# Two-layer relational graph convolution on one core: on-device tile/window schedule, ring-buffered row gathers, one-hot scatter matmuls, residual and layer norm

A Trainium2 kernel in raw Bass, reviewed for correctness before it was run.

## The reference

~~~python
import numpy as np
import jax
import jax.numpy as jnp
def _softmax(x, axis=-1):
    return jax.nn.softmax(x, axis=axis)
def _gelu(x):
    return jax.nn.gelu(x, approximate=True)
def _silu(x):
    return jax.nn.silu(x)
def _sigmoid(x):
    return jax.nn.sigmoid(x)
def _layernorm(x, axis=-1, eps=1e-05):
    m = jnp.mean(x, axis=axis, keepdims=True)
    v = jnp.var(x, axis=axis, keepdims=True)
    return (x - m) / jnp.sqrt(v + eps)
def _scatter_add(tgt, idx, src, axis=0):
    return tgt.at[idx].add(src)
def _segment_sum(src, seg, n):
    return jax.ops.segment_sum(src, seg, n)
kernel_name = 'mk_gnn_resnorm_d1_gnn_r8_859a8e'
def setup_inputs(seed: int=0):
    np.random.seed(seed)
    _w = jnp.asarray
    def _rec_inputs():
        import jax
        import jax.numpy as jnp
        _gk = jax.random.key(seed)
        x = -0.0003713 + 1 * jax.random.normal(jax.random.fold_in(_gk, 1), (12500, 128), jnp.float32)
        src = jax.random.randint(jax.random.fold_in(_gk, 2), (200000,), 0, 12500, jnp.int32)
        dst = jax.random.randint(jax.random.fold_in(_gk, 3), (200000,), 0, 12500, jnp.int32)
        _o = jnp.argsort(dst, stable=True)
        src = src[_o]
        dst = dst[_o]
        edge_type_8 = jax.random.randint(jax.random.fold_in(_gk, 12), (200000,), 0, 8, jnp.int32)
        return (x, src, dst, edge_type_8)
    x, src, dst, edge_type_8 = _rec_inputs()
    def _L0_gnn_setup():
        import jax, jax.numpy as jnp
        import numpy as np
        N_NODES = 12500
        N_EDGES = 200000
        HIDDEN = 128
        N_REL = 8
        N_BASES = 8
        N_LAYERS = 2
        def _rgcn_conv(x, src, dst, et, basis, comp, root, bias):
            W = jnp.einsum('rb,bio->rio', comp, basis)
            xw = jnp.einsum('ni,rio->nro', x, W)
            msgs = xw[src, et]
            seg = dst * N_REL + et
            summed = jax.ops.segment_sum(msgs, seg, num_segments=N_NODES * N_REL)
            cnt = jax.ops.segment_sum(jnp.ones((msgs.shape[0],), x.dtype), seg, num_segments=N_NODES * N_REL)
            mean = summed / jnp.maximum(cnt, 1.0)[:, None]
            agg = mean.reshape(N_NODES, N_REL, HIDDEN).sum(axis=1)
            return agg + x @ root + bias
        key = jax.random.key(seed)
        ks = jax.random.split(key, 8)
        x = jax.random.normal(ks[0], (N_NODES, HIDDEN), dtype=jnp.float32)
        edge_index = jax.random.randint(ks[1], (2, N_EDGES), 0, N_NODES, dtype=jnp.int64)
        edge_type = jax.random.randint(ks[2], (N_EDGES,), 0, N_REL, dtype=jnp.int64)
        s = 1.0 / np.sqrt(HIDDEN)
        basis = jax.random.normal(ks[3], (N_LAYERS, N_BASES, HIDDEN, HIDDEN), dtype=jnp.float32) * s
        comp = jax.random.normal(ks[4], (N_LAYERS, N_REL, N_BASES), dtype=jnp.float32) * (1.0 / np.sqrt(N_BASES))
        root = jax.random.normal(ks[5], (N_LAYERS, HIDDEN, HIDDEN), dtype=jnp.float32) * s
        bias = jnp.zeros((N_LAYERS, HIDDEN), dtype=jnp.float32)
        return {'x': x, 'edge_index': edge_index, 'edge_type': edge_type, 'basis': basis, 'comp': comp, 'root': root, 'bias': bias}
    _L0_gnn_all = _L0_gnn_setup()
    _L0_gnn_in = {k: v for k, v in _L0_gnn_all.items() if k in ('basis', 'comp', 'root', 'bias')}
    del _L0_gnn_all
    return {'x': x, 'src': src, 'dst': dst, 'edge_type_8': edge_type_8, 'L0_gnn_basis': _L0_gnn_in['basis'], 'L0_gnn_comp': _L0_gnn_in['comp'], 'L0_gnn_root': _L0_gnn_in['root'], 'L0_gnn_bias': _L0_gnn_in['bias']}
def reference(x, src, dst, edge_type_8, L0_gnn_basis, L0_gnn_comp, L0_gnn_root, L0_gnn_bias):
    import jax
    import jax.numpy as jnp
    def _L0_gnn_ref(x, edge_index, edge_type, basis, comp, root, bias):
        import jax, jax.numpy as jnp
        import numpy as np
        N_NODES = 12500
        N_EDGES = 200000
        HIDDEN = 128
        N_REL = 8
        N_BASES = 8
        N_LAYERS = 2
        def _rgcn_conv(x, src, dst, et, basis, comp, root, bias):
            W = jnp.einsum('rb,bio->rio', comp, basis)
            xw = jnp.einsum('ni,rio->nro', x, W)
            msgs = xw[src, et]
            seg = dst * N_REL + et
            summed = jax.ops.segment_sum(msgs, seg, num_segments=N_NODES * N_REL)
            cnt = jax.ops.segment_sum(jnp.ones((msgs.shape[0],), x.dtype), seg, num_segments=N_NODES * N_REL)
            mean = summed / jnp.maximum(cnt, 1.0)[:, None]
            agg = mean.reshape(N_NODES, N_REL, HIDDEN).sum(axis=1)
            return agg + x @ root + bias
        src, dst = (edge_index[0], edge_index[1])
        h = x
        for l in range(N_LAYERS):
            h_new = _rgcn_conv(h, src, dst, edge_type, basis[l], comp[l], root[l], bias[l])
            h_new = jax.nn.relu(h_new)
            h = h_new + h
        return h
    edge_index = jnp.stack([src, dst])
    x = _layernorm(x + _L0_gnn_ref(x, edge_index, edge_type_8, L0_gnn_basis, L0_gnn_comp, L0_gnn_root, L0_gnn_bias), axis=-1)
    return x
_drawn_inputs = setup_inputs
def setup_inputs(seed=0):
    import zlib
    import numpy as np
    out = dict(_drawn_inputs(seed))
    spreads = {'L0_gnn_bias': (0.0, 0.1)}
    factors = {}
    for name, (base, spread) in spreads.items():
        noise = np.random.default_rng([zlib.crc32(name.encode()), seed]).standard_normal(out[name].shape)
        drawn = base * np.exp(spread * noise) if base else spread * noise
        out[name] = jnp.asarray(drawn.astype(out[name].dtype))
    for name, factor in factors.items():
        out[name] = (out[name] * factor).astype(out[name].dtype)
    return out
~~~

## The kernel

A first version; none has passed the check yet.

The kernel keeps node features transposed in SBUF and walks the dst-sorted edges in 128-edge tiles, paired with 16-node windows by a schedule computed on the device. Source rows are gathered into a 96-slot ring, scaled by one over the per-relation count and scattered by a one-hot matmul into 128 (relation, node) columns. They are then projected with the eight combined relation weights and added to `aggT`, which starts as root product plus bias. After layer 0 the rows go to `h1_rows` for the next gathers, and after layer 1 the residual sum is normalised and stored.

~~~python
import numpy as np
import concourse.bass as bass
from concourse import mybir
from concourse.alu_op_type import AluOpType as ALU
from contextlib import ExitStack
F32 = mybir.dt.float32
I32 = mybir.dt.int32
ACT = mybir.ActivationFunctionType
P = 128
EPS = 1e-5
def build(nc, x, srcT, src_tail, dst, et, basis, comp, root, bias, out):
    N, H = x.shape
    E = dst.shape[0]
    LAYERS, RELS, BASES = comp.shape
    TILES = -(-E // P)
    FULL = E // P
    WIN = P // RELS
    WINDOWS = -(-N // WIN)
    BATCH = 8
    BATCHES = -(-(TILES + WINDOWS - 1) // BATCH)
    GROUPS = -(-BATCHES * BATCH // P)
    RING = 96
    HALF = RING // 2
    FLIGHT = 16
    LAG = RING - FLIGHT
    ROUNDS = TILES // RING
    REST = TILES - ROUNDS * RING
    assert REST <= HALF and ROUNDS >= 4
    ROWS = 125
    COLS = E // ROWS
    BLK = COLS // 64
    assert ROWS * COLS == E and COLS % 64 == 0 and E % 64 == 0
    TROWS = -(-TILES // P)
    TLAST = TILES - (TROWS - 1) * P
    CH = 512
    CHUNKS = -(-N // CH)
    SPAN = 8
    assert SPAN * P >= P + WINDOWS
    BIG = 100000.0
    def width(c):
        return min(CH, N - c * CH)
    def parts(c):
        return [(k, min(P, width(c) - k)) for k in range(0, width(c), P)]
    pairs = nc.dram_tensor("pairs", (TILES, 2 * P), F32).ap()
    h1_rows = nc.dram_tensor("h1_rows", (N, H), F32).ap()
    step_tile = nc.dram_tensor("step_tile", (GROUPS * P, 2), I32).ap()
    step_col = nc.dram_tensor("step_col", (GROUPS * P, 1), I32).ap()
    OFF0 = 15
    tile_step = nc.dram_tensor("tile_step", (16 + TROWS * P, 1), I32).ap()
    with ExitStack() as ctx:
        def sb(name, shape, dt=F32):
            return ctx.enter_context(nc.sbuf_tensor(name, shape, dt))
        def sem(name):
            return ctx.enter_context(nc.semaphore(name))
        hT = sb("hT", [P, N])
        aggT = sb("aggT", [P, (WINDOWS + 1) * WIN])
        ring = sb("ring", [P, RING * P])
        relnorm = sb("relnorm", [P, 2, GROUPS * P])
        W = sb("W", [P, LAYERS, RELS * H])
        onehot = sb("onehot", [P, 2 * BATCH, P])
        S = sb("S", [P, 2, BATCH * P])
        rows = sb("rows", [P, 2 * BATCH, P])
        iota = rows[:, 0:SPAN, :].rearrange("p k c -> p (k c)")
        seg_order = sb("seg_order", [P, P])
        ident = sb("ident", [P, P])
        ones = sb("ones", [P, P])
        part = sb("part", [P, 1])
        step_no = sb("step_no", [P, GROUPS])
        tile_base = sb("tile_base", [P, TROWS])
        rootW = sb("rootW", [P, LAYERS, H])
        biasT = sb("biasT", [P, LAYERS])
        compB = sb("compB", [P, LAYERS * RELS * BASES])
        idx = sb("idx", [P, 2, HALF], I32)
        idx_rest = sb("idx_rest", [P, REST], I32)
        sched_i = sb("sched_i", [TROWS, P], I32)
        before = sb("before", [TROWS, TROWS])
        carry = sb("carry", [TROWS, 1])
        offT = sb("offT", [P, TROWS])
        one_dd = sb("one_dd", [P, TROWS, 2])
        found = sb("found", [P, GROUPS, 2])
        tmpg = sb("tmpg", [P, 3, GROUPS])
        win128 = sb("win128", [P, GROUPS])
        idxg = sb("idxg", [P, GROUPS], I32)
        stile = sb("stile", [P, GROUPS, 2], I32)
        scol = sb("scol", [P, GROUPS], I32)
        pair_in = sb("pair_in", [P, 2, 2, 2, 64])
        rel_in = sb("rel_in", [P, 2, 2, P])
        pad_pair = sb("pad_pair", [1, 2, 64])
        first_last = sb("first_last", [P, 4])
        ends = sb("ends", [P, 2 * RELS])
        bounds = sb("bounds", [P, 4 * RELS])
        init = sb("init", [P, 2 * RELS])
        stats = sb("stats", [P, 2, 4, 6])
        moments = sb("moments", [P, 2, 4, 2])
        rstd = sb("rstd", [P, 2, 3, 4])
        epsc = sb("epsc", [P, 1])
        bank = [ctx.enter_context(nc.psum_tensor(f"bank{i}", [P, 512], F32)) for i in range(8)]
        a = 0
        def carve(n):
            nonlocal a
            v = aggT[0:ROWS, a:a + n]
            a += n
            return v
        dst_f = carve(COLS + 2)
        et_f = carve(COLS)
        keep = carve(COLS + 1)
        pair_f = carve(2 * COLS)
        count = carve(COLS)
        mine = carve(COLS)
        dst_i, et_i = dst_f.bitcast(I32), et_f.bitcast(I32)
        total = dst_f[:, 0:COLS]
        pair_v = pair_f.rearrange("p (b t k) -> p b t k", t=2, k=64)
        key = pair_v[:, :, 0, :]
        tile_nodes = aggT[0:TROWS, a:a + 2 * P].bitcast(I32).rearrange("p (k j) -> p k j", k=2)
        tile_win = aggT[0:TROWS, a + 2 * P:a + 4 * P].rearrange("p (k j) -> p k j", k=2)
        sched = aggT[0:TROWS, a + 4 * P:a + 8 * P].rearrange("p (k j) -> p k j", k=4)
        assert a + 8 * P <= aggT.shape[1]
        spare = relnorm[:, :, :].rearrange("p t s -> p (t s)")
        MASKS = 12
        mask = hT[:, 0:MASKS * SPAN * P].rearrange("p (b s) -> p b s", b=MASKS)
        diag = spare[:, 0:8 * P].rearrange("p (k c) -> p k c", c=P)
        at = 8 * P
        boundT = spare[0:RELS, at:at + 4 * P].rearrange("p (k c) -> p k c", k=4)
        runT = spare[0:RELS, at + 4 * P:at + 8 * P].rearrange("p (k c) -> p k c", k=4)
        assert at + 8 * P <= 2 * GROUPS * P
        basis_sb = onehot[:, :, :].rearrange("p (l b) o -> p l b o", l=LAYERS)
        x_in = S[:, :, :].rearrange("p a (b c) -> p (a b) c", b=2)
        rows_out = x_in
        final_x = onehot[:, :, :].rearrange("p (a b) o -> p a (b o)", a=4)
        iota_done, const_done = sem("iota_done"), sem("const_done")
        cleared = sem("cleared")
        tiles_in, edges_in, weights_in, rest_in = sem("tiles_in"), sem("edges_in"), sem("weights_in"), sem("rest_in")
        x_loaded = [sem(f"x_loaded{k}") for k in range(4)]
        x_turned, x_kept = sem("x_turned"), sem("x_kept")
        diag_made, diag_used, w_summed, w_kept = sem("diag_made"), sem("diag_used"), sem("w_summed"), sem("w_kept")
        dve_step = sem("dve_step")
        to_pe, from_pe = sem("sched_to_pe"), sem("sched_from_pe")
        mask_made, mask_used = sem("mask_made"), sem("mask_used")
        sched_ready, tables_out = sem("sched_ready"), sem("tables_out")
        bounds_to_pe, bounds_from_pe = sem("bounds_to_pe"), sem("bounds_from_pe")
        pairs_ready, pairs_out = sem("pairs_ready"), sem("pairs_out")
        pair_got = [sem(f"pair_got{k}") for k in range(2)]
        rel_made, table_turned, table_kept = sem("rel_made"), sem("table_turned"), sem("table_kept")
        h1_made, h1_turned, h1_kept = sem("h1_made"), sem("h1_turned"), sem("h1_kept")
        h1_out = [sem(f"h1_out{k}") for k in range(4)]
        h2_made, h2_turned, v_made, ln_ready, ln_done = (sem("h2_made"), sem("h2_turned"), sem("v_made"),
                                                         sem("ln_ready"), sem("ln_done"))
        var_ready, std_ready = sem("var_ready"), sem("std_ready")
        x_again = [sem(f"x_again{k}") for k in range(4)]
        out_done = [sem(f"out_done{k}") for k in range(4)]
        class Layer:
            def __init__(self, n):
                self.n = n
                self.got = [sem(f"got{k}_{n}") for k in range(FLIGHT)]
                self.idx_in = [sem(f"idx_in{k}_{n}") for k in range(2)]
                self.landed = sem(f"landed_{n}")
                self.root_made = sem(f"root_made_{n}")
                self.agg_ready = sem(f"agg_ready_{n}")
                self.onehots = sem(f"onehots_{n}")
                self.weighted = sem(f"weighted_{n}")
                self.scattered = sem(f"scattered_{n}")
                self.s_kept = sem(f"s_kept_{n}")
                self.projected = sem(f"projected_{n}")
                self.added = sem(f"added_{n}")
        layers = [Layer(n) for n in range(LAYERS)]
        def move_rows(eng, dram, sbuf, c, to_dram, done):
            whole = width(c) // P * P
            for lo, n, w in ((0, P, whole), (whole, width(c) - whole, width(c) - whole)):
                if w:
                    d = dram[c * CH + lo:c * CH + lo + w, :].rearrange("(t p) f -> p t f", p=n)
                    s = sbuf[0:n, lo:lo + w // n * H].rearrange("p (t f) -> p t f", f=H)
                    eng.dma_start(*((d, s) if to_dram else (s, d))).then_inc(done, 16)
        def store_rows(eng, dram, sbuf, c, done):
            move_rows(eng, dram, sbuf, c, True, done)
        def moves(c):
            return (width(c) >= P) + (width(c) % P > 0)
        def stores(k, upto=CHUNKS):
            return sum(moves(c) for c in range(k, upto, 4))
        def keep_w(act, q):
            act.wait_ge(w_summed, q + 1)
            nc.scalar.activation(W[:, q // 2, q % 2 * 512:(q % 2 + 1) * 512], bank[4 + q % 2][:], ACT.Copy).then_inc(w_kept, 1)
        def over_batches(eng, body):
            for b in range(4):
                body(b, b, b >= 2)
            turns = BATCHES // 4
            with eng.Fori(1, turns) as i:
                for u in range(4):
                    body(i * 4 + u, u, True)
            for b in range(turns * 4, BATCHES):
                body(b, b % 4, True)
        def norm(dve, v, c, link):
            q, x_v = c % 2, final_x[:, c % 4]
            dve.wait_ge(h2_turned, c + 1)
            dve.wait_ge(x_again[c % 4], 16 * stores(c % 4, c + 1))
            if c >= 2:
                dve.wait_ge(ln_done, c - 1)
            for k, n in parts(c):
                last = v.tensor_tensor(x_v[0:n, k:k + H], x_v[0:n, k:k + H], bank[q][0:n, k:k + H], ALU.add)
            last.then_inc(v_made, 1)
            dve.wait_ge(v_made, c + 1)
            for i, (k, n) in enumerate(parts(c)):
                if n < P:
                    link(v.memset(moments[:, q, i, :], 1.0))
                link(v.bn_stats(stats[0:n, q, i, :], x_v[0:n, k:k + H]))
            for i, (k, n) in enumerate(parts(c)):
                ins = v.bn_aggr(moments[0:n, q, i, :], stats[0:n, q, i, :])
            m = len(parts(c))
            link(ins)
            dve.sem_inc(var_ready, 1)
            dve.wait_ge(std_ready, c + 1)
            link(v.reciprocal(rstd[:, q, 1, 0:m], rstd[:, q, 0, 0:m]))
            link(v.scalar_tensor_tensor(rstd[:, q, 2, 0:m], moments[:, q, 0:m, 0], -1.0, rstd[:, q, 1, 0:m],
                                        ALU.mult, ALU.mult))
            dve.sem_inc(ln_ready, 1)
        block = ctx.enter_context(nc.Block())
        @block.gpsimd
        def _(pool):
            g = nc.gpsimd
            g.memset(idx_rest[:], 0)
            g.memset(ones[:], 1.0)
            g.iota(part[:], pattern=[[0, 1]], base=0, channel_multiplier=1, allow_small_or_imprecise_dtypes=True)
            g.iota(iota, pattern=[[1, SPAN * P]], base=0, channel_multiplier=0, allow_small_or_imprecise_dtypes=True)
            g.iota(seg_order[:].rearrange("p (r n) -> p r n", r=RELS), pattern=[[1, RELS], [RELS, WIN]], base=0,
                   channel_multiplier=0, allow_small_or_imprecise_dtypes=True)
            g.iota(step_no[:], pattern=[[P, GROUPS]], base=0, channel_multiplier=1, allow_small_or_imprecise_dtypes=True)
            g.iota(tile_base[:], pattern=[[P, TROWS]], base=0, channel_multiplier=0, allow_small_or_imprecise_dtypes=True)
            g.drain().then_inc(iota_done, 1)
            def gather(L, table, slot, index):
                g.indirect_dma_start(out=ring[:, slot * P:(slot + 1) * P], out_offset=None, in_=table,
                                     in_offset=bass.IndirectOffsetOnAxis(ap=index, axis=0)
                                     ).then_inc(L.got[slot % FLIGHT], 16)
            def turn(L, table, t):
                for slot in range(RING):
                    if slot % HALF == 0:
                        pool.wait_ge(L.idx_in[slot // HALF], 16 * (t + 1))
                        pool.nop(nofuse=True)
                    if isinstance(t, int) and t == 0:
                        if slot >= FLIGHT:
                            pool.wait_ge(L.landed, slot - FLIGHT + 1)
                    else:
                        pool.wait_ge(L.landed, t * RING + (slot - FLIGHT + 1))
                        pool.nop(nofuse=True)
                    gather(L, table, slot, idx[:, slot // HALF, slot % HALF:slot % HALF + 1])
            for L, table in zip(layers, (x, h1_rows)):
                if L.n == 1:
                    for k in range(4):
                        pool.wait_ge(h1_out[k], 16 * stores(k))
                turn(L, table, 0)
                if L.n == 0:
                    pool.wait_ge(sched_ready, 1)
                    pool.wait_ge(pairs_out, 32)
                    for k in range(GROUPS):
                        if k >= 2:
                            pool.wait_ge(rel_made, k - 1)
                        g.indirect_dma_start(out=pair_in[:, k % 2].rearrange("p b t k -> p (b t k)"), out_offset=None,
                                             in_=pairs, in_offset=bass.IndirectOffsetOnAxis(ap=idxg[:, k:k + 1], axis=0)
                                             ).then_inc(pair_got[k % 2], 16)
                with pool.Fori(1, ROUNDS) as t:
                    turn(L, table, t)
                pool.wait_ge(rest_in, 32)
                for slot in range(REST):
                    pool.wait_ge(L.landed, ROUNDS * RING + slot - FLIGHT + 1)
                    gather(L, table, slot, idx_rest[:, slot:slot + 1])
        @block.sync
        def _(sp):
            def load_idx(L, chunk, k):
                sp.dma_start(idx[:, k], srcT[:, bass.ds(chunk * HALF, HALF)]).then_inc(L.idx_in[k], 16)
            load_idx(layers[0], 0, 0)
            load_idx(layers[0], 1, 1)
            sp.wait_ge(cleared, 1)
            with nc.allow_non_contiguous_dma(reason="one element of each tile of edges"):
                def nodes_at(first, rows, cols, to):
                    span = dst[first:first + rows * cols * P].rearrange("(t j k) -> t j k", j=cols, k=P)
                    sp.dma_start(to, span[:, :, 0]).then_inc(tiles_in, 16)
                t = TROWS - 1
                nodes_at(0, t, P, tile_nodes[0:t, 0, :])
                nodes_at(t * P * P, 1, TLAST - 1, tile_nodes[t:t + 1, 0, 0:TLAST - 1])
                sp.dma_start(tile_nodes[t:t + 1, 0, TLAST - 1:TLAST],
                             dst[(TILES - 1) * P:(TILES - 1) * P + 1].rearrange("(a b) -> a b", a=1)).then_inc(tiles_in, 16)
                nodes_at(P - 1, 1, P - 1, tile_nodes[0:1, 1, 1:P])
                nodes_at(P * P - 1, t - 1, P, tile_nodes[1:t, 1, :])
                nodes_at(t * P * P - 1, 1, TLAST - 1, tile_nodes[t:t + 1, 1, 0:TLAST - 1])
                sp.dma_start(tile_nodes[t:t + 1, 1, TLAST - 1:TLAST],
                             dst[(TILES - 1) * P - 1:(TILES - 1) * P].rearrange("(a b) -> a b", a=1)).then_inc(tiles_in, 16)
                sp.wait_ge(cleared, 2)
                sp.dma_start(dst_i[:, 1:COLS + 1], dst.rearrange("(p c) -> p c", c=COLS)).then_inc(edges_in, 16)
                sp.dma_start(dst_i[1:ROWS, 0:1], dst[COLS - 1:E - 1].rearrange("(p c) -> p c", c=COLS)[:, 0:1]
                             ).then_inc(edges_in, 16)
                sp.dma_start(dst_i[0:ROWS - 1, COLS + 1:COLS + 2], dst[COLS:E].rearrange("(p c) -> p c", c=COLS)[:, 0:1]
                             ).then_inc(edges_in, 16)
                sp.dma_start(et_i, et.rearrange("(p c) -> p c", c=COLS)).then_inc(edges_in, 16)
                sp.wait_ge(iota_done, 1)
                sp.dma_start(idx_rest[:, 0:REST - 1], srcT[:, ROUNDS * RING:FULL]).then_inc(rest_in, 16)
                sp.dma_start(idx_rest[0:E - FULL * P, REST - 1:REST], src_tail.rearrange("(p a) -> p a", a=1)
                             ).then_inc(rest_in, 16)
            def pass_on(L, i, n, free):
                if free:
                    _, done = nc.values_load_multi_w_load_instructions(
                        tile_step[bass.ds(i - LAG + 16, FLIGHT), :].rearrange("k a -> a k"),
                        engines=[mybir.EngineType.SP], min_val=1, max_val=GROUPS * P)
                up_to = i + FLIGHT if isinstance(i, int) else sp.snap(i + FLIGHT)
                for k in range(n):
                    if free:
                        sp.wait_ge(L.weighted, done[k])
                    sp.wait_ge(L.got[k], up_to)
                    sp.sem_inc(L.landed, 1)
            def turn(L, t, reload=(True, True), first=False):
                for half in range(2):
                    for k in range(HALF // FLIGHT):
                        at = half * HALF + k * FLIGHT
                        if first and at == LAG:
                            sp.wait_ge(tables_out, 48)
                        pass_on(L, t * RING + at, FLIGHT, not first or at >= LAG)
                    if reload[half]:
                        load_idx(L, 2 * t + 2 + half, half)
            for L in layers:
                turn(L, 0, first=True)
                with sp.Fori(1, ROUNDS - 1) as t:
                    turn(L, t)
                turn(L, ROUNDS - 1, reload=(False, False))
                for i in range(0, REST, FLIGHT):
                    pass_on(L, ROUNDS * RING + i, min(FLIGHT, REST - i), True)
                if L.n == 0:
                    load_idx(layers[1], 0, 0)
                    load_idx(layers[1], 1, 1)
                    for c in range(CHUNKS):
                        sp.wait_ge(h1_kept, c + 1)
                        store_rows(sp, h1_rows, rows_out[:, c % 4], c, h1_out[c % 4])
            for c in range(CHUNKS):
                sp.wait_ge(ln_done, c + 1)
                store_rows(sp, out, rows_out[:, c % 4], c, out_done[c % 4])
            for k in range(4):
                sp.wait_ge(out_done[k], 16 * stores(k))
        @block.scalar
        def _(act):
            s = nc.scalar
            for c in range(4):
                move_rows(act, x, x_in[:, c], c, False, x_loaded[c])
            act.dma_start(basis_sb, basis.rearrange("l b i o -> i l b o")).then_inc(weights_in, 16)
            act.dma_start(rootW[:], root.rearrange("l i o -> i l o")).then_inc(weights_in, 16)
            act.dma_start(compB[:], comp.rearrange("l r b -> (l r b)").rearrange("(a n) -> a n", a=1)
                          .to_broadcast([P, LAYERS * RELS * BASES])).then_inc(weights_in, 16)
            with nc.allow_non_contiguous_dma(reason="bias by feature"):
                act.dma_start(biasT[:], bias.rearrange("l o -> o l")).then_inc(weights_in, 16)
            for c in range(CHUNKS):
                act.wait_ge(x_turned, c + 1)
                s.activation(hT[:, c * CH:c * CH + width(c)], bank[c % 2][:, 0:width(c)], ACT.Copy).then_inc(x_kept, 1)
                if c + 4 < CHUNKS:
                    move_rows(act, x, x_in[:, c % 4], c + 4, False, x_loaded[c % 4])
            act.wait_ge(sched_ready, 1)
            with nc.allow_non_contiguous_dma(reason="tables by step"):
                act.dma_start(tile_step[OFF0:OFF0 + TROWS * P, :].rearrange("(t j) a -> t (j a)", j=P), sched_i[:]
                              ).then_inc(tables_out, 16)
                act.dma_start(step_tile.rearrange("(g p) c -> p g c", p=P), stile[:]).then_inc(tables_out, 16)
                act.dma_start(step_col.rearrange("(g p) a -> p (g a)", p=P), scol[:]).then_inc(tables_out, 16)
            act.wait_ge(weights_in, 64)
            for n in range(LAYERS * RELS * BASES):
                if n >= 8:
                    act.wait_ge(diag_used, n - 7)
                s.activation(diag[:, n % 8], ident[:], ACT.Copy, scale=compB[:, n:n + 1]).then_inc(diag_made, 1)
                if n % 32 == 31 and n >= 63:
                    keep_w(act, n // 32 - 1)
            keep_w(act, LAYERS * 2 - 1)
            act.wait_ge(pairs_ready, 1)
            flat = pairs.rearrange("t k -> (t k)")
            act.dma_start(flat[0:2 * E].rearrange("(p c) -> p c", p=ROWS), pair_f).then_inc(pairs_out, 16)
            act.dma_start(flat[2 * E:TILES * 2 * P].rearrange("(a c) -> a c", a=1), pad_pair[:].rearrange("a t k -> a (t k)")
                          ).then_inc(pairs_out, 16)
            for k in range(GROUPS):
                act.wait_ge(table_turned, k + 1)
                s.activation(relnorm[:, :, k * P:(k + 1) * P], bank[6 + k % 2][:, 0:2 * P].rearrange("p (t s) -> p t s", t=2),
                             ACT.Copy).then_inc(table_kept, 1)
            def keep_half(L, b, u, half):
                act.wait_ge(L.scattered, b * BATCH + (half + 1) * BATCH // 2)
                if half == 0 and (not isinstance(b, int) or b >= 2):
                    act.wait_ge(L.projected, b - 1)
                s.activation(S[:, u % 2, half * 512:(half + 1) * 512], bank[2 * (u % 2) + half][:], ACT.Copy
                             ).then_inc(L.s_kept, 1)
            def weigh_batch(L, b, u, late):
                _, v = nc.values_load_multi_w_load_instructions(
                    step_tile[bass.ds(b * BATCH, BATCH), :].rearrange("(a s) c -> a (s c)", a=1),
                    engines=[mybir.EngineType.Activation], min_val=0, max_val=(RING - 1) * P)
                for k in range(BATCH):
                    act.wait_ge(L.landed, v[2 * k])
                    act.nop(nofuse=True)
                    if late:
                        act.wait_ge(L.scattered, (b - 2) * BATCH + k + 1)
                    s.activation(rows[:, u % 2 * BATCH + k, :], ring[:, bass.ds(v[2 * k + 1], P)], ACT.Copy,
                                 scale=relnorm[:, 1, bass.ds(b * BATCH + k, 1)]).then_inc(L.weighted, 1)
                    if k % 4 == 3 and (not isinstance(b, int) or b >= 1):
                        keep_half(L, b - 1, (u + 3) % 4, k // 4)
            for L in layers:
                act.wait_ge(pairs_out if L.n == 0 else h1_made, 32 if L.n == 0 else CHUNKS)
                act.wait_ge(tables_out, 48)
                for c in range(CHUNKS):
                    act.wait_ge(L.root_made, c + 1)
                    s.activation(aggT[:, c * CH:c * CH + width(c)], bank[c % 2][:, 0:width(c)], ACT.Identity,
                                 bias=biasT[:, L.n:L.n + 1]).then_inc(L.agg_ready, 1)
                over_batches(act, lambda b, u, late: weigh_batch(L, b, u, late))
                for half in range(2):
                    keep_half(L, BATCHES - 1, (BATCHES - 1) % 4, half)
                if L.n == 0:
                    for c in range(CHUNKS):
                        act.wait_ge(h1_turned, c + 1)
                        if c >= 4:
                            act.wait_ge(h1_out[c % 4], 16 * stores(c % 4, c))
                        for k, n in parts(c):
                            last = s.activation(rows_out[0:n, c % 4, k:k + H], bank[c % 2][0:n, k:k + H], ACT.Copy)
                        last.then_inc(h1_kept, 1)
            for c in range(4):
                move_rows(act, x, final_x[:, c], c, False, x_again[c])
            for c in range(CHUNKS):
                np_ = len(parts(c))
                act.wait_ge(var_ready, c + 1)
                s.activation(rstd[:, c % 2, 0, 0:np_], moments[:, c % 2, 0:np_, 1], ACT.Sqrt, bias=epsc[:]).then_inc(std_ready, 1)
                act.wait_ge(ln_ready, c + 1)
                if c >= 4:
                    act.wait_ge(out_done[c % 4], 16 * stores(c % 4, c))
                for i, (k, n) in enumerate(parts(c)):
                    last = s.activation(rows_out[0:n, c % 4, k:k + H], final_x[0:n, c % 4, k:k + H], ACT.Identity,
                                        bias=rstd[0:n, c % 2, 2, i:i + 1], scale=rstd[0:n, c % 2, 1, i:i + 1])
                last.then_inc(ln_done, 1)
                if c + 4 < CHUNKS:
                    act.wait_ge(ln_done, c + 1)
                    move_rows(act, x, final_x[:, c % 4], c + 4, False, x_again[c % 4])
        @block.tensor
        def _(pe):
            t = nc.tensor
            pe.wait_ge(const_done, 1)
            pe.wait_ge(to_pe, 1)
            t.matmul(bank[2][0:TROWS, 0:1], before[:], sched[:, 1, P - 1:P], start=True, stop=True).then_inc(from_pe, 1)
            pe.wait_ge(to_pe, 2)
            t.transpose(bank[2][:, 0:TROWS], sched[:, 2, :], ident[0:TROWS, 0:TROWS])
            t.transpose(bank[2][:, TROWS:2 * TROWS], sched[:, 0, :], ident[0:TROWS, 0:TROWS]).then_inc(from_pe, 1)
            pe.wait_ge(iota_done, 1)
            for k in range(GROUPS):
                if k < TROWS:
                    pe.wait_ge(mask_made, k + 1)
                for i in range(min(k + 1, TROWS)):
                    m = mask[:, i % MASKS, (k - i) * P:(k - i + 1) * P] if k - i < SPAN else ones[:]
                    last = t.matmul(bank[3][:, 2 * k:2 * k + 2], m, one_dd[:, i, :], start=(i == 0),
                                    stop=(i == min(k, TROWS - 1)))
                last.then_inc(mask_used, 1)
            for c in range(CHUNKS):
                pe.wait_ge(x_loaded[c % 4], 16 * stores(c % 4, c + 1))
                if c >= 2:
                    pe.wait_ge(x_kept, c - 1)
                for k, n in parts(c):
                    last = t.transpose(bank[c % 2][:, k:k + n], x_in[0:n, c % 4, k:k + H], ident[0:n, 0:n])
                last.then_inc(x_turned, 1)
            pe.wait_ge(bounds_to_pe, 1)
            for k in range(4):
                last = t.transpose(bank[2][0:RELS, k * P:k * P + ROWS], bounds[0:ROWS, k * RELS:(k + 1) * RELS],
                                   ident[0:ROWS, 0:ROWS])
            last.then_inc(bounds_from_pe, 1)
            pe.wait_ge(bounds_to_pe, 2)
            for k in range(2):
                last = t.transpose(bank[2][0:ROWS, k * RELS:(k + 1) * RELS], runT[:, k, 0:ROWS], ident[0:RELS, 0:RELS])
            last.then_inc(bounds_from_pe, 1)
            for n in range(LAYERS * RELS * BASES):
                pe.wait_ge(diag_made, n + 1)
                l, r, b = n // (RELS * BASES), n // BASES % RELS, n % BASES
                q = 2 * l + r // 4
                if n % 32 == 0 and q >= 2:
                    pe.wait_ge(w_kept, q - 1)
                last = t.matmul(bank[4 + q % 2][:, r % 4 * H:(r % 4 + 1) * H], diag[:, n % 8], basis_sb[:, l, b, :],
                                start=(b == 0), stop=(b == BASES - 1))
                last.then_inc(diag_used, 1)
                if n % 32 == 31:
                    pe.wait_ge(diag_used, n + 1)
                    pe.sem_inc(w_summed, 1)
            for k in range(GROUPS):
                pe.wait_ge(rel_made, k + 1)
                if k >= 2:
                    pe.wait_ge(table_kept, k - 1)
                t.transpose(bank[6 + k % 2][:, 0:P], rel_in[:, k % 2, 0], ident[:])
                t.transpose(bank[6 + k % 2][:, P:2 * P], rel_in[:, k % 2, 1], ident[:]).then_inc(table_turned, 1)
            def scatter(L, b, u, late):
                if late:
                    pe.wait_ge(L.s_kept, 2 * b - 2)
                for k in range(BATCH):
                    pe.wait_ge(L.weighted, b * BATCH + k + 1)
                    pe.wait_ge(L.onehots, b * BATCH + k + 1)
                    at = u % 2 * BATCH + k
                    t.matmul(bank[2 * (u % 2) + k // 4][:, k % 4 * P:(k % 4 + 1) * P], rows[:, at, :], onehot[:, at, :],
                             start=True, stop=True).then_inc(L.scattered, 1)
            def project(L, b, u, lots):
                pe.wait_ge(L.s_kept, 2 * b + 2)
                if lots:
                    pe.wait_ge(L.added, (b - 3) * BATCH)
                for r in range(RELS):
                    last = t.matmul(bank[4 + u % 4][:, 0:BATCH * WIN], W[:, L.n, r * H:(r + 1) * H],
                                    S[:, u % 2, :].rearrange("p (k r n) -> p k r n", r=RELS, n=WIN)[:, :, r, :],
                                    start=(r == 0), stop=(r == RELS - 1))
                last.then_inc(L.projected, 1)
            for L in layers:
                for c in range(CHUNKS):
                    if L.n == 0 and c < 2:
                        pe.wait_ge(x_kept, CHUNKS)
                    if L.n == 1 and c < 2:
                        pe.wait_ge(h1_kept, CHUNKS - 1 + c)
                    if c >= 2:
                        pe.wait_ge(L.agg_ready, c - 1)
                    t.matmul(bank[c % 2][:, 0:width(c)], rootW[:, L.n, :], hT[:, c * CH:c * CH + width(c)],
                             start=True, stop=True).then_inc(L.root_made, 1)
                pe.wait_ge(L.agg_ready, CHUNKS)
                pe.wait_ge(w_kept, 2 * LAYERS)
                def body(b, u, late):
                    scatter(L, b, u, late)
                    if not isinstance(b, int) or b >= 1:
                        project(L, b - 1, (u + 3) % 4, not isinstance(b, int) or b >= 5)
                over_batches(pe, body)
                project(L, BATCHES - 1, (BATCHES - 1) % 4, True)
                made, turned, kept = ((h1_made, h1_turned, h1_kept) if L.n == 0 else (h2_made, h2_turned, v_made))
                for c in range(CHUNKS):
                    pe.wait_ge(made, c + 1)
                    if c >= 2:
                        pe.wait_ge(kept, c - 1)
                    for k, n in parts(c):
                        last = t.transpose(bank[c % 2][0:n, k:k + H], hT[:, c * CH + k:c * CH + k + n], ident[:])
                    last.then_inc(turned, 1)
        @block.vector
        def _(dve):
            v = nc.vector
            chain = [0]
            def link(ins):
                chain[0] += 1
                ins.then_inc(dve_step, 1)
                dve.wait_ge(dve_step, chain[0])
            link(v.memset(tile_nodes, 0))
            dve.sem_inc(cleared, 1)
            v.memset(dst_i[:, 0:1], N + 1)
            link(v.memset(dst_i[:, COLS + 1:COLS + 2], N + 1))
            dve.sem_inc(cleared, 1)
            v.memset(pad_pair[:, 0, :], -1.0)
            v.memset(pad_pair[:, 1, :], 0.0)
            v.memset(epsc[:], EPS)
            v.memset(runT, 0.0)
            dve.wait_ge(iota_done, 1)
            v.tensor_scalar(ident[:], iota[:, 0:P], part[:], None, ALU.is_equal)
            link(v.tensor_scalar(before[:], iota[0:TROWS, 0:TROWS], part[0:TROWS], None, ALU.is_gt))
            dve.sem_inc(const_done, 1)
            dve.wait_ge(tiles_in, 7 * 16)
            link(v.tensor_scalar(tile_nodes, tile_nodes, WIN.bit_length() - 1, None, ALU.logical_shift_right))
            link(v.tensor_copy(tile_win, tile_nodes))
            link(v.memset(tile_win[0:1, 1, 0:1], -1.0))
            link(v.scalar_tensor_tensor(sched[:, 0, :], tile_win[:, 0, :], -1.0, tile_win[:, 1, :], ALU.add, ALU.subtract))
            link(v.tensor_tensor_scan(sched[:, 1, :], ones[0:TROWS, :], sched[:, 0, :], 0.0, ALU.mult, ALU.add))
            dve.sem_inc(to_pe, 1)
            dve.wait_ge(from_pe, 1)
            link(v.tensor_copy(carry[:], bank[2][0:TROWS, 0:1]))
            link(v.tensor_scalar(sched[:, 3, :], sched[:, 1, :], carry[:], None, ALU.add))
            link(v.tensor_tensor(sched[:, 2, :], tile_win[:, 0, :], sched[:, 3, :], ALU.subtract))
            link(v.tensor_copy(sched_i[:], sched[:, 2, :]))
            dve.sem_inc(to_pe, 1)
            dve.wait_ge(from_pe, 2)
            v.tensor_scalar(tmpg[:, 0, 0:1], part[:], float(TLAST), BIG, ALU.is_ge, ALU.mult)
            v.memset(one_dd[:, :, 0], 1.0)
            v.tensor_copy(one_dd[:, :, 1], bank[2][:, TROWS:2 * TROWS])
            link(v.tensor_tensor(offT[:], bank[2][:, 0:TROWS], tile_base[:], ALU.subtract))
            link(v.tensor_tensor(offT[:, TROWS - 1:TROWS], offT[:, TROWS - 1:TROWS], tmpg[:, 0, 0:1], ALU.add))
            for i in range(TROWS):
                if i >= MASKS:
                    dve.wait_ge(mask_used, i - MASKS + SPAN)
                w = min(SPAN, GROUPS - i) * P
                v.tensor_scalar(mask[:, i % MASKS, 0:w], iota[:, 0:w], offT[:, i:i + 1], None, ALU.is_ge).then_inc(mask_made, 1)
            dve.wait_ge(edges_in, 64)
            v.tensor_tensor(keep, dst_i[:, 1:COLS + 2], dst_i[:, 0:COLS + 1], ALU.is_equal)
            v.tensor_scalar(first_last[0:ROWS, 0:1], dst_i[:, 1:2], float(RELS), None, ALU.mult)
            v.tensor_scalar(first_last[0:ROWS, 1:2], dst_i[:, COLS:COLS + 1], float(RELS), None, ALU.mult)
            link(v.scalar_tensor_tensor(key, dst_i[:, 1:COLS + 1].rearrange("p (b k) -> p b k", k=64), float(RELS),
                                        et_i.rearrange("p (b k) -> p b k", k=64), ALU.mult, ALU.add))
            dve.wait_ge(mask_used, GROUPS)
            link(v.tensor_copy(found[:], bank[3][:, 0:2 * GROUPS].rearrange("p (g c) -> p g c", c=2)))
            tile1 = found[:, :, 0]
            link(v.tensor_tensor(tmpg[:, 0, :], found[:, :, 1], step_no[:], ALU.add))
            v.tensor_scalar(win128[:], tmpg[:, 0, :], float(P), None, ALU.mult)
            v.tensor_scalar(scol[:], tmpg[:, 0, :], float(WINDOWS), float(WIN), ALU.min, ALU.mult)
            v.tensor_scalar(idxg[:], tile1, -1.0, None, ALU.add)
            v.tensor_copy(stile[:, :, 0], tile1)
            link(v.tensor_scalar(tmpg[:, 1, :], tile1, -1.0, None, ALU.add))
            for k in range(1, ROUNDS + 1):
                link(v.tensor_scalar(tmpg[:, 2, :], tile1, float(k * RING + 1), float(RING), ALU.is_ge, ALU.mult))
                link(v.tensor_tensor(tmpg[:, 1, :], tmpg[:, 1, :], tmpg[:, 2, :], ALU.subtract))
            link(v.tensor_scalar(stile[:, :, 1], tmpg[:, 1, :], float(P), None, ALU.mult))
            dve.sem_inc(sched_ready, 1)
            v.tensor_scalar(ends[0:ROWS, 0:RELS], iota[0:ROWS, 0:RELS], first_last[0:ROWS, 0:1], None, ALU.add)
            link(v.tensor_scalar(ends[0:ROWS, RELS:], iota[0:ROWS, 0:RELS], first_last[0:ROWS, 1:2], None, ALU.add))
            mine_v = mine.rearrange("p (b k) -> p b k", k=64)
            for r in range(2 * RELS):
                link(v.tensor_scalar(mine_v, key, ends[0:ROWS, r:r + 1], 0.0, ALU.is_equal, ALU.add,
                                     accum_out=bounds[0:ROWS, r:r + 1]))
            link(v.tensor_tensor(first_last[0:ROWS, 2:3], first_last[0:ROWS, 0:1], first_last[0:ROWS, 1:2], ALU.is_equal))
            v.tensor_scalar(bounds[0:ROWS, 2 * RELS:3 * RELS], ones[0:ROWS, 0:RELS], first_last[0:ROWS, 2:3], keep[:, 0:1],
                            ALU.mult, ALU.mult)
            link(v.tensor_scalar(bounds[0:ROWS, 3 * RELS:], ones[0:ROWS, 0:RELS], first_last[0:ROWS, 2:3],
                                 keep[:, COLS:COLS + 1], ALU.mult, ALU.mult))
            dve.sem_inc(bounds_to_pe, 1)
            dve.wait_ge(bounds_from_pe, 1)
            link(v.tensor_copy(boundT[:, :, 0:ROWS], bank[2][0:RELS, :].rearrange("p (k c) -> p k c", k=4)[:, :, 0:ROWS]))
            v.tensor_tensor_scan(runT[:, 2, 0:ROWS], boundT[:, 2, 0:ROWS], boundT[:, 1, 0:ROWS], 0.0, ALU.mult, ALU.add)
            link(v.tensor_tensor_scan(runT[:, 3, 0:ROWS][:, ::-1], boundT[:, 3, 0:ROWS][:, ::-1],
                                      boundT[:, 0, 0:ROWS][:, ::-1], 0.0, ALU.mult, ALU.add))
            v.tensor_copy(runT[:, 0, 1:ROWS], runT[:, 2, 0:ROWS - 1])
            link(v.tensor_tensor(runT[:, 1, 0:ROWS - 1], runT[:, 2, 0:ROWS - 1], runT[:, 3, 1:ROWS], ALU.add))
            dve.sem_inc(bounds_to_pe, 1)
            dve.wait_ge(bounds_from_pe, 2)
            link(v.tensor_copy(init[0:ROWS, :], bank[2][0:ROWS, 0:2 * RELS]))
            for r in range(RELS):
                link(v.tensor_scalar(mine, et_i, float(r), None, ALU.is_equal))
                link(v.tensor_tensor_scan(total, keep[:, 0:COLS], mine, init[0:ROWS, r:r + 1], ALU.mult, ALU.add))
                link(v.tensor_tensor_scan(total[:, ::-1], keep[:, 1:COLS + 1][:, ::-1], total[:, ::-1],
                                          init[0:ROWS, RELS + r:RELS + r + 1], ALU.mult, ALU.max))
                link(v.scalar_tensor_tensor(count if r == 0 else mine, et_i, float(r), total, ALU.is_equal, ALU.mult))
                if r:
                    link(v.tensor_tensor(count, count, mine, ALU.add))
            link(v.tensor_scalar(count, count, 1.0, None, ALU.max))
            link(v.reciprocal(pair_v[:, :, 1, :], count.rearrange("p (b k) -> p b k", k=64)))
            dve.sem_inc(pairs_ready, 1)
            for k in range(GROUPS):
                dve.wait_ge(pair_got[k % 2], 16 * (k // 2 + 1))
                if k >= 2:
                    dve.wait_ge(table_turned, k - 1)
                v.tensor_copy(rel_in[:, k % 2, 1].rearrange("p (b k) -> p b k", b=2), pair_in[:, k % 2, :, 1, :])
                v.tensor_scalar(rel_in[:, k % 2, 0].rearrange("p (b k) -> p b k", b=2), pair_in[:, k % 2, :, 0, :],
                                win128[:, k:k + 1], None, ALU.subtract).then_inc(rel_made, 1)
            dve.wait_ge(table_kept, GROUPS)
            dve.wait_ge(tables_out, 48)
            dve.wait_ge(w_kept, 2 * LAYERS)
            def one_step(L, b, u, k, late):
                if late:
                    dve.wait_ge(L.scattered, (b - 2) * BATCH + k + 1)
                st = bass.ds(b * BATCH + k, 1)
                v.tensor_scalar(onehot[:, u % 2 * BATCH + k, :], seg_order[:], relnorm[:, 0, st], None, ALU.is_equal
                                ).then_inc(L.onehots, 1)
            def add_step(L, b, u, k, col, first):
                if k == 0:
                    dve.wait_ge(L.projected, b + 1)
                if not first:
                    dve.wait_ge(L.added, b * BATCH + k)
                to = aggT[:, bass.ds(col, WIN)]
                v.tensor_tensor(to, to, bank[4 + u % 4][:, k * WIN:(k + 1) * WIN], ALU.add).then_inc(L.added, 1)
            def columns(b):
                _, cols = nc.values_load_multi_w_load_instructions(
                    step_col[bass.ds(b * BATCH, BATCH), :].rearrange("s a -> a s"), engines=[mybir.EngineType.DVE],
                    min_val=0, max_val=WINDOWS * WIN)
                return cols
            AFTER = 3
            for L in layers:
                dve.wait_ge(L.agg_ready, CHUNKS)
                def body(b, u, late):
                    adding = not isinstance(b, int) or b >= AFTER
                    if adding:
                        cols = columns(b - AFTER)
                    for k in range(BATCH):
                        one_step(L, b, u, k, late)
                        if adding:
                            add_step(L, b - AFTER, (u - AFTER) % 4, k, cols[k],
                                     isinstance(b, int) and b == AFTER and k == 0)
                over_batches(dve, body)
                for b in range(BATCHES - AFTER, BATCHES):
                    cols = columns(b)
                    for k in range(BATCH):
                        add_step(L, b, b % 4, k, cols[k], False)
                dve.wait_ge(L.added, BATCHES * BATCH)
                made = h1_made if L.n == 0 else h2_made
                for c in range(CHUNKS):
                    w = slice(c * CH, c * CH + width(c))
                    v.scalar_tensor_tensor(hT[:, w], aggT[:, w], 0.0, hT[:, w], ALU.max, ALU.add).then_inc(made, 1)
                    if L.n == 1 and c >= 1:
                        norm(dve, v, c - 1, link)
            norm(dve, v, CHUNKS - 1, link)
def kernel(x, src, dst, edge_type_8, L0_gnn_basis, L0_gnn_comp, L0_gnn_root, L0_gnn_bias):
    import concourse.bacc as bacc
    from concourse.bass_utils import run_bass_kernel_spmd
    src = np.asarray(src)
    full = src.shape[0] // P * P
    arrays = {
        "x": np.asarray(x),
        "srcT": np.ascontiguousarray(src[:full].reshape(-1, P).T),
        "src_tail": np.ascontiguousarray(src[full:]),
        "dst": np.asarray(dst), "et": np.asarray(edge_type_8),
        "basis": np.asarray(L0_gnn_basis), "comp": np.asarray(L0_gnn_comp),
        "root": np.asarray(L0_gnn_root), "bias": np.asarray(L0_gnn_bias),
    }
    arrays = {k: np.ascontiguousarray(a) for k, a in arrays.items()}
    nc = bacc.Bacc("TRN2", target_bir_lowering=False, num_devices=1)
    args = [nc.dram_tensor(k, a.shape, mybir.dt.from_np(a.dtype), kind="ExternalInput").ap() for k, a in arrays.items()]
    out = nc.dram_tensor("out", arrays["x"].shape, F32, kind="ExternalOutput").ap()
    build(nc, *args, out)
    r = run_bass_kernel_spmd(nc, [arrays], core_ids=[0])
    return r.results[0]["out"]
~~~

## The check

The check is the build for the chip, then a run in the instruction-level simulator with its race detector on. The run must end, and the outputs must be finite and agree with the reference within bounds. The ways it can end:

A. it passes
B. a data race: two accesses to the same memory (SBUF, PSUM or DRAM) that nothing orders, a PSUM bank conflict among them
C. a semaphore race: a wait that different increments can meet, or an increment or clear that is not ordered with a wait and can change what the wait sees
D. deadlock or hang: instructions wait on each other for ever, whether the build finds the cycle, the simulator stops, or the run times out
E. NaN or inf turns up in an output or on the way
F. wrong values: finite, but they differ from the reference by more than the check allows
G. a read of memory that was never written or still holds another tile's data, or an access out of bounds
H. the build refuses the kernel: no space, an operand or instruction that the hardware rules do not allow, or a check of the builder such as low-precision accumulation
I. the chip stops the program with an error

## The review, before the run

Sizes: TILES=1563, WINDOWS=782, BATCHES=293 (exactly 2344 steps), GROUPS=19, ROUNDS=16, REST=27, TROWS=13, TLAST=27, CHUNKS=25 (odd, last width 212).

**Space.** SBUF with 32-byte padding is about 212,260 of about 212,800 bytes. All eight PSUM banks are used, and there are about 109 semaphores. It is tight but fits.

**Ring.**
- Tile j uses `got[j%16]` at value 16·(j//16+1), which is `i + FLIGHT`.
- `landed` for tile j releases the gather of j+16, which overwrites tile j−80.
- The SP wait reads `tile_step[j-64]`, which is start(j−79), so tile j−80 is fully weighed. Safe, including the rest tiles.
- Each `idx` half is reloaded only after its 48 gathers landed.

**Schedule.** start(t)=w0−D and window=s+D both hold. The mask span of 1024 covers 910. Mask slot 0 is reused after `mask_used` 8. Pad tiles get BIG. Indices stay within 1562 and columns within 12512+16.

**Batch pipeline.**
- Scatter reuses its banks after `s_kept` 2b−2, `S` after `projected` b−1, and `rows`/`onehot` after scatter b−2.
- Project reuses its bank after `added` (b−3)·8.
- Adds trail by three batches, and no wait cycle was found.

**Counts across rows, norm, final stores.** The forward and backward scans with `init` are right. DMA semaphore totals agree with `stores()`, including the two-part last chunk. Dependent Vector operations go through `link` or a wait such as the one on `v_made`.

**Overlays.** `hT` as masks, `aggT` as edge scratch, `relnorm` as diag/runT, and `S` as row staging are each ordered through a later semaphore. Layer 1's writes to `S` follow `h1_out` through Pool, `landed` and Scalar.

**Doubtful 1: PSUM at the layer boundary.**
- After layer 0, PE transposes chunk c into `bank[c % 2]`, and Scalar copies it out and increments `h1_kept`.
- Layer 1's root matmuls reuse banks 0 and 1 behind `pe.wait_ge(h1_kept, CHUNKS - 1 + c)`.
- With 25 chunks the last one, 24, sits in bank 0 and chunk 23 in bank 1.
- Root c=0 writes bank 0 but waits only for 24, which covers chunks 0 to 23. Reading chunk 24 out of bank 0 is what makes the count 25. Root c=1 waits for 25, although bank 1 needs only 24.
- The thresholds fit an even chunk count and are swapped here.
- No other edge helps. The last transpose waited for `h1_kept` 23, and `h1_made` orders only `hT`. Layer 1's `agg_ready` waits start at c=2.
- Scalar, just after count 24, reads two blocks of bank 0 while PE, woken by the same count, writes all 512 columns. The two accesses are unordered in the same bank and quadrants. The Trainium skill's PSUM page calls this a collision, with the reader getting wrong data.

**Doubtful 2: the tail of `aggT`.**
- `aggT` has 12528 columns, but root plus bias writes only 0 to 12499, and the edge scratch stops at 12227.
- Window 781 adds into 12496–12511, and padded steps add into 12512–12527.
- `v.tensor_tensor(to, to, ...)` therefore reads 12500 and beyond without any earlier write, so NaN in the simulator.
- `hT` takes only the first 12500 columns, so this NaN never reaches the output. It would stop the run only if intermediate NaN or unwritten reads are refused, and then it comes first, at the end of layer 0. A memset of the tail is needed anyway.

**Numerics.** Keys and counts are exact in fp32. Sqrt and reciprocal are ordinary here.

**Least trust:** `pe.wait_ge(h1_kept, CHUNKS - 1 + c)`, which leaves bank 0 unprotected at this chunk count. The tail of `aggT` is second.

Chances: A 3%, B 56%, C 2%, D 3%, E 16%, F 4%, G 10%, H 5%, I 1%.

Forecast: B.

## The result

The version read memory that it had not written, or went out of bounds.

~~~text
RuntimeError: Attempt to read data for sbuf tensor aggT (id: 7) accessed memory that's partially uninitialized
~~~

## The repair

A later version passed the same check. Against the failing version:

~~~diff
--- before.py
+++ after.py
@@ -298,11 +298,10 @@
                     _, done = nc.values_load_multi_w_load_instructions(
                         tile_step[bass.ds(i - LAG + 16, FLIGHT), :].rearrange("k a -> a k"),
                         engines=[mybir.EngineType.SP], min_val=1, max_val=GROUPS * P)
-                up_to = i + FLIGHT if isinstance(i, int) else sp.snap(i + FLIGHT)
                 for k in range(n):
+                    sp.wait_ge(L.got[k], i + FLIGHT)
                     if free:
                         sp.wait_ge(L.weighted, done[k])
-                    sp.wait_ge(L.got[k], up_to)
                     sp.sem_inc(L.landed, 1)
             def turn(L, t, reload=(True, True), first=False):
                 for half in range(2):
@@ -394,7 +393,7 @@
                 act.wait_ge(tables_out, 48)
                 for c in range(CHUNKS):
                     act.wait_ge(L.root_made, c + 1)
-                    s.activation(aggT[:, c * CH:c * CH + width(c)], bank[c % 2][:, 0:width(c)], ACT.Identity,
+                    s.activation(aggT[:, c * CH:c * CH + width(c)], bank[2 + c % 2][:, 0:width(c)], ACT.Identity,
                                  bias=biasT[:, L.n:L.n + 1]).then_inc(L.agg_ready, 1)
                 over_batches(act, lambda b, u, late: weigh_batch(L, b, u, late))
                 for half in range(2):
@@ -497,11 +496,9 @@
                 for c in range(CHUNKS):
                     if L.n == 0 and c < 2:
                         pe.wait_ge(x_kept, CHUNKS)
-                    if L.n == 1 and c < 2:
-                        pe.wait_ge(h1_kept, CHUNKS - 1 + c)
                     if c >= 2:
                         pe.wait_ge(L.agg_ready, c - 1)
-                    t.matmul(bank[c % 2][:, 0:width(c)], rootW[:, L.n, :], hT[:, c * CH:c * CH + width(c)],
+                    t.matmul(bank[2 + c % 2][:, 0:width(c)], rootW[:, L.n, :], hT[:, c * CH:c * CH + width(c)],
                              start=True, stop=True).then_inc(L.root_made, 1)
                 pe.wait_ge(L.agg_ready, CHUNKS)
                 pe.wait_ge(w_kept, 2 * LAYERS)
@@ -535,6 +532,7 @@
             v.memset(pad_pair[:, 0, :], -1.0)
             v.memset(pad_pair[:, 1, :], 0.0)
             v.memset(epsc[:], EPS)
+            v.memset(aggT[:, N:], 0.0)
             v.memset(runT, 0.0)
             dve.wait_ge(iota_done, 1)
             v.tensor_scalar(ident[:], iota[:, 0:P], part[:], None, ALU.is_equal)
~~~

## Which parts matter

Each of these was run through the same check:

- the repair without its part at lines 301 to 305 (from `up_to = i + FLIGHT if isinstance(i, int) else sp.snap(i + FLIGHT)`) of the failing version: passed the check
- only the part of the repair at lines 397 to 397 (from `s.activation(aggT[:, c * CH:c * CH + width(c)], bank[c % 2][:, 0:width`) of the failing version: read memory that it had not written, or went out of bounds ("RuntimeError: Attempt to read data for psum tensor bank2 (id: 3) accessed memory that's partially uninitialized")
- only the part of the repair at lines 538 to 538 (from `v.memset(runT, 0.0)`) of the failing version: failed with a data race ("PsumBankConflict: PSUM bank conflict (core 0): Activation READ(bank0) and the earlier PE WRITE(bank0) both use PSUM bank 0, partitions 0-31, and nothing orders them: the earlier instruction is PE instruction #5254 and engine Activation is only synchronized with PE instructions through #5253. Two engines may not access one 2048-byte PSUM bank within the same 32-partition quadrant at the same time, reads included and whether or not their bytes overlap (here partitions 0-127 on PE and 0-127 on Activation): the bank is one single-ported RAM per partition and")
- the repair without its part at lines 397 to 397 (from `s.activation(aggT[:, c * CH:c * CH + width(c)], bank[c % 2][:, 0:width`) of the failing version: gave wrong values ("output 0 (12500, 128): relative error 6.799e-01 (under 2e-2 is asked for); farthest at (9720, 86): 3.0250930786132812 for -2.0390830039978027")
- the repair without its part at lines 500 to 504 (from `if L.n == 1 and c < 2:`) of the failing version: read memory that it had not written, or went out of bounds ("RuntimeError: Attempt to read data for psum tensor bank2 (id: 3) accessed memory that's partially uninitialized")
- only the part of the repair at lines 301 to 305 (from `up_to = i + FLIGHT if isinstance(i, int) else sp.snap(i + FLIGHT)`) of the failing version: read memory that it had not written, or went out of bounds, as before

## Why

**The fault.** `aggT = sb("aggT", [P, (WINDOWS + 1) * WIN])` has 783·16 = 12528 columns, while the node count is 12500.

Two things write it before the adds. The edge scratch carved out of it ends at column 11203 + 8·128 = 12227. The root pass writes `aggT[:, c * CH:c * CH + width(c)]`, whose last chunk is 212 wide, so it stops at column 12499. Columns 12500 to 12527 are written by neither.

`add_step` reads and rewrites sixteen columns at a time: `to = aggT[:, bass.ds(col, WIN)]`, then `v.tensor_tensor(to, to, ...)`. Window 781 starts at column 12496, so four of its columns are written and twelve are not, which fits the word "partially". Unused schedule steps are clamped to window 782, columns 12512 to 12527, all unwritten. Steps run in window order, so window 781 comes before any clamped step.

All of this happens in layer 0's adds, before the `h1` transposes. That is why it stops the run ahead of the second fault.

**The line that removes the message** is `v.memset(aggT[:, N:], 0.0)`. With that line alone the run got past the read, so the unwritten columns lay at N and beyond. It defines what is read, but changes no result: `hT[:, w]` takes only columns below 12500.

**A second fault stood behind it.** With the memset alone the check reports a conflict between Activation READ(bank0) and PE WRITE(bank0). Counting matmuls and transposes from 1, waits left out, to the end of layer 0's transposes gives:
- 3 + 169 for the schedule
- 98 for x
- 6 for the bounds
- 128 for the weights
- 38 for the tables
- 25 root matmuls
- 2344 scatters
- 293·8 = 2344 projections
- 98 for h1

The sum is 5253, the last instruction that Activation is synchronized with. #5254 is then layer 1's first root matmul. `pe.wait_ge(h1_kept, CHUNKS - 1 + c)` lets it start at 24, while chunk 24, still being copied out, sits in bank 0 and brings the count to 25.

The repair moves the root product to `bank[2 + c % 2]` in both the matmul and the Activation read, and drops that wait. This is a cure. Banks 2 and 3 were emptied before the last projection. Banks 0 and 1 are next written by the scatter after `pe.wait_ge(L.agg_ready, CHUNKS)`, which Activation raises after its `h1` copies.

The two lines belong together:
- Moving only the reader (line 397 alone, or the repair without lines 500 to 504) reads bank2 partly unwritten.
- Moving the writer and the memset without the reader gives relative error 6.799e-01, because Activation copies old contents of banks 0 and 1.

These two failures are products of half a move, not faults of the original.

**Unrelated lines.** The change from `up_to` and `sp.snap` to `i + FLIGHT`, with the reordered waits, is not needed: the repair without it passed, and alone it failed as before.

**Not settled.** The message names no column, so the exact step is read from the code. The bank move without the memset was not run. Keeping banks 0 and 1 with the memset and both early waits at `CHUNKS` was not run either.

## On a chip

By the code, the unwritten read should do no harm on a chip: the add is elementwise and columns from 12500 on are never copied to `hT`, so only the checker objects. The bank conflict behind it is different: the Trainium skill's page on PSUM says that such an overlap raises an error, ends the run with status 1004 and mostly gives the reader wrong data.

## The review in hindsight

The review found the cause with the right numbers (12528 columns, 12500 written, window 781 at 12496) and even said the memset was needed, but it chose another letter.

The step that went wrong is the weight given to a sentence that was true as a condition: "It would stop the run only if intermediate NaN or unwritten reads are refused, and then it comes first". Whether an unwritten read is refused was left open and then weighted against, with 10% for G and 16% for E under 56% for B. The harmlessness of the value was allowed to count, though a refusal of unwritten bytes does not ask where the value goes.

The code settled the order: `add_step` in layer 0 runs before the `h1` transposes, so this read had to be cleared before the bank conflict could be first.

The account of the bank conflict was correct. The run with only the memset reports that same pair, Activation reading bank 0 and PE writing it, and the instruction count places it at layer 1's first root matmul.

## What to carry to other kernels

When a buffer is padded past the real size so that fixed-width windows fit, check that the padding is written before any read-modify-write reaches it, even if the result is thrown away. When several faults are found, order them by where they occur in the run: here the earliest decided the first message, and clearing it uncovered the next. Where PSUM banks alternate by chunk, redo the wait thresholds for an odd chunk count, and move writer and reader to new banks together.
